# Two graph message-passing layers with layer normalisation and residual sums

A Trainium2 kernel in raw Bass, and a series of changes to it. Each change is traced through the code, then its result is given.

Each supertile holds six groups of 128 edges. In layer 0 the Pool engine gathers four or five groups by indirect DMA, and the tensor engine fetches the rest with one-hot `pick` matmuls whose result the vector engine selects into `z`. The scalar engine scales the rows by edge weight, the tensor engine sums them through a 32-column `onehot` window into `total0_ps`, and the vector engine adds that window to `acc`. Afterwards the scalar and Pool engines stage columns of `acc`, the tensor engine folds them through an identity matmul, and the vector engine writes their sum with `x_sb` to `squares` before the next normalisation and layer 1. Supertiles run in rings of six, and counting semaphores such as `pick_ready`, `picked`, `selected`, `msg0_ready`, `sum0_ready` and `acc0_done` order the engines.

## The inputs

The reference program's inputs, by name, type and shape:

~~~text
x: float32 [12500, 32]
src: int32 [400000]
dst: int32 [400000]
edge_attr_32: float32 [400000, 32]
edge_attr_4: float32 [400000, 4]
edge_weight: float32 [400000]
L1_gnn_W1: float32 [32, 64]
L1_gnn_b1: float32 [64]
L1_gnn_W2: float32 [64, 256]
L1_gnn_b2: float32 [256]
L1_gnn_si_w0: float32 [8, 8]
L1_gnn_si_w1: float32 [8, 8]
~~~

## The kernel

This version passes the check below. Parts that the changes do not touch are left out, as marked.

~~~python
from contextlib import ExitStack
import concourse.bass as bass
from concourse import mybir
P = 128
G = 6
SUP = G * P
HALF = SUP // 2
WIN = 32
R0 = 6
R1 = 6
MUL = 8
D = 4 * MUL
HID = 64
BLK = MUL * MUL
WN = 4 * BLK
PC = 5 * MUL
VEC = 2 * MUL
TILE = MUL * PC + 3 * MUL
C110 = 3 ** -0.5
PEG = 3
PERIOD = 3
EXTRA = 2
SLOTS = PERIOD + EXTRA
BATCH = PERIOD
PE1 = R1 - 1
GB = 7
GT = G - 1
PAIR = 2
JG = 4
EPS = 1e-5
# ... lines 31 to 34 left out
ALU = mybir.AluOpType
ACT = mybir.ActivationFunctionType
AX = mybir.AxisListType.X
def largest_divisor(n, most):
    return max(k for k in range(1, most + 1) if n % k == 0)
def gnn_two_layers(nc, x, src_t, src_pe, src_last, dst_flat, dst_t, ew_t, ft_sh, sh_one, w1_2, b1_2, w2_2, si_mat, iota,
                   rows, ident, stacked, b2_2, marks, out):
    N = x.shape[0]
    T = src_t.shape[1]
    S = T // G
    NP = largest_divisor(N, 125)
    J = N // NP
    GR = J // JG
    GU = largest_divisor(GR, 5)
    CH = GR // GU
    SPP = largest_divisor(S, 125)
    SK = S // SPP
    NPE = src_pe.shape[0]
    KP = largest_divisor(NPE, P)
    KK = NPE // KP
    NWIN = -(-N // WIN)
    AW = NWIN * WIN + WIN
    NC = -(-N // (GB * P))
    KD = NC * GB * D
    DIV_BITS, DIV_BY = 10, 147
# ... lines 60 to 63 left out
    def gathered_by_pool(r):
        return GT - 1 if r % PERIOD < EXTRA else GT
    def first_pick(b, r):
        return b * (R0 // PERIOD * SLOTS) + r // PERIOD * SLOTS + 2 * (r % PERIOD)
    def picks_of(r):
        return G - gathered_by_pool(r)
    def extra_row(b, r):
        return b * (R0 // PERIOD * EXTRA) + r // PERIOD * EXTRA + r % PERIOD
    def on_pe(r):
        return r < PE1
    def nth(b, r):
        return (b - 1) * PE1 + r
    def arrivals(b, r):
        return 16 * (G + b * (GT if on_pe(r) else G))
    def before(b, r, ring, k):
        return b + (r - k) // ring, (r - k) % ring
    with ExitStack() as ctx:
        def sb(name, shape, dt=F32):
            return ctx.enter_context(nc.sbuf_tensor(name, shape, dt))
        def psum(name, shape):
            return ctx.enter_context(nc.psum_tensor(name, shape, F32))
        def sem(name):
            return ctx.enter_context(nc.semaphore(name))
        def sems(name, ring):
            return [sem(f"{name}{r}") for r in range(ring)]
        h0_dram = nc.dram_tensor("h0_table", [N, D], F32).ap()
        h1_dram = nc.dram_tensor("h1_table", [N, D], F32).ap()
        base_dram = nc.dram_tensor("base_table", [S], I32).ap()
        key_dram = nc.dram_tensor("key_table", [NPE, 1, P], F32).ap()
        span_dram = nc.dram_tensor("span_table", [S], I32).ap()
# ... lines 94 to 101 left out
        total1_ps = sc_ps[0:D, 384:384 + WIN]
        fold_ps = w_ps[:].rearrange("p q k n -> p (q k) n")
        total0_ps = [fold_ps[0:D, PEG + 1, 0:WIN], hp_ps[0:D, 0:WIN]]
        hidden_ps = w_ps[:, 1, 2, 0:HALF]
        iota_ps = sc_ps[:, TILE:TILE + WIN]
        rows_ps = sc_ps[:, TILE + WIN:TILE + WIN + GB]
        acc = sb("acc", [D, AW])
        x_sb = sb("x_sb", [NP, J * D])
        big = sb("big", [P, max(J * D, KD)])
        st_sum, st_neg, st_var = (sb(n, [NP, J]) for n in ("st_sum", "st_neg", "st_var"))
        st_std, st_inv = sb("st_std", [NP, J]), st_neg
        st_eps = st_var
        squares = sb("squares", [P, J * D])
        feat = sb("feat", [P, max(GU, R0 + R0 // PERIOD * EXTRA), JG * D])
        prod_flat = sb("prod", [P, 3 * G * TILE])
        stages = [prod_flat[:, at:at + GU * NP].rearrange("p (k n) -> p k n", k=GU) for at in (0, 16 * WN)]
        stage = stages[0]
        idx_all = sb("idx_all", [P, T], I32)
        ew_all = squares[:, 0:T]
        dst_sb = prod_flat[0:SPP, 0:SK * SUP].bitcast(I32)
        key_part = idx_all[0:KP, 2 * R0 * G:2 * R0 * G + KK * P]
        key_group = idx_all[0:KP, 2 * R0 * G + KK * P:2 * R0 * G + 2 * KK * P]
        key_low = key_group.bitcast(F32)
        rel_sb = sb("rel_sb", [P, T])
        base_row, span_row = sb("base_row", [1, S], I32), prod_flat[0:1, 8 * WN:8 * WN + S].bitcast(I32)
        span_max = sb("span_max", [1, 1], I32)
        base_bc = sb("base_bc", [P, S], I32)
        least, most = sb("least", [SPP, SK]), sb("most", [SPP, SK])
        least_i, span_i = sb("least_i", [SPP, SK], I32), sb("span_i", [SPP, SK], I32)
        iota_sb = sb("iota_sb", [P, WIN])
        rows_sb = sb("rows_sb", [P, GB])
        wide_dst, wide_near = sb("wide_dst", [P, G]), sb("wide_near", [P, G])
        id_sb = sb("id_sb", [P, P])
        stacked_sb = sb("stacked_sb", [P, WIN])
        reduced_sb = sb("reduced_sb", [P, 2, MUL, 4])
# ... lines 137 to 149 left out
        def in_spare(first, words):
            return spare_cols[:, first:first + words]
        FT, HD, CF, NR1 = R1 // 2 * (HALF + 2 * G * 4), 2 * HALF, 2 * G * MUL * 5, G * WIN
        ft_sh_sb = in_spare(0, FT).rearrange("p (k n) -> p k n", k=R1 // 2)
        def ft_of(r):
            return ft_sh_sb[(r % 2) * 2 * D:(r % 2 + 1) * 2 * D, r // 2, 0:HALF]
        def sh_of(r):
            first = HALF + (r % 2) * G * 4
            return ft_sh_sb[:, r // 2, first:first + G * 4].rearrange("p (g c) -> p g c", c=4)
# ... lines 159 to 214 left out
        prod_step, msg1_ready, sum1_ready, sum1_reduced, sum1_folded, acc1_done = (
            sem(n) for n in ("prod_step", "msg1_ready", "sum1_ready", "sum1_reduced", "sum1_folded", "acc1_done"))
        def supertiles(eng, ring, body, lag=0, written_out=0):
            full = S // ring - written_out
            for s in range(ring):
                body(0, s, s)
            with eng.Fori(1, full) as b:
                for r in range(ring):
                    body(b, r, None)
            for s in range(full * ring, S + lag):
                body(s // ring, s % ring, s)
        def groups(eng, body):
            for k in range(GU):
                body(k, k, True, 0)
            if GR > GU:
                with eng.Fori(1, GR // GU) as g:
                    for k in range(GU):
                        body(g * GU + k, k, False, g)
        assert JG * D == P and G == 6 and 4 * WN == 1024 and 3 * BATCH > PE1 > BATCH
        def stage_chunk(op, c, js, staged):
            for j in js:
                cols = acc[:, 0:N].rearrange("r (p n j) -> r j n p", p=NP, j=JG)[:, j, c * GU:(c + 1) * GU, :]
                last = op(stages[c % 2][j * D:(j + 1) * D], cols)
            last.then_inc(staged, 1)
        span_ready = sem("span_ready")
        wide_free, wide_in, wide_z = ([sem(f"{n}{layer}") for layer in (0, 1)] for n in ("wide_free", "wide_in", "wide_z"))
        wide_step, wide_hot, wide_sum = ([sem(f"{n}{layer}") for layer in (0, 1)] for n in ("wide_step", "wide_hot", "wide_sum"))
        wide_added = [sem("wide_added0"), sem("wide_added1")]
        wide_partial, wide_reduced = sem("wide_partial"), sem("wide_reduced")
        def in_rows(count):
            even = count // 16 * 16
            return [lot for lot in (slice(0, even), slice(even, count)) if lot.stop > lot.start]
        NR = len(in_rows(NP))
        def if_wide(eng):
            eng.wait_ge(span_ready, 1)
            return eng.If(eng.value_load(span_max[0:1, 0:1], min_val=0, max_val=N - 1) >= WIN)
        block = ctx.enter_context(nc.Block())
        @block.sync
        def _(sp):
            first_cols, rest_cols = slice(0, 2 * R0 * G), slice(2 * R0 * G, T)
            def chunk(c):
                return slice(c * J // CH * D, (c + 1) * J // CH * D)
# ... lines 257 to 263 left out
            def store_features(turn, dram):
                for c in range(CH):
                    sp.wait_ge(h_ready, turn * CH + c + 1)
                    for lot in in_rows(NP):
                        sp.dma_start(dram.rearrange("(p j) d -> p (j d)", p=NP)[lot, chunk(c)], big[lot, chunk(c)]
                                     ).then_inc(h_out, 16)
            store_features(0, h0_dram)
            sp.dma_start(ew_all[:, first_cols], ew_t[:, first_cols]).then_inc(ew_in[0], 16)
            def load_blocks(rows, first, last):
                return sp.dma_start(table[:, first * D:last * D].rearrange("a (k d) -> a k d", d=D),
                                    rows[first * P:last * P].rearrange("(k a) d -> a k d", a=P))
            def load_last_block(rows):
                whole = N // P
                return sp.dma_start(table[0:N - whole * P, whole * D:(whole + 1) * D], rows[whole * P:N])
            def load_tables():
# ... lines 279 to 281 left out
                def load_piece(q):
                    load_blocks(h0_dram, cuts[q], cuts[q + 1]).then_inc(table_in[q // 2], 16)
                sp.wait_ge(h_out, 16 * CH * NR)
                load_piece(0)
                load_piece(1)
# ... lines 287 to 321 left out
            def wide_loads(layer, loads):
                with if_wide(sp):
                    with sp.Fori(0, S) as n:
                        sp.wait_ge(wide_free[layer], n + 1)
                        sp.dma_start(idx[:, 0, :], src_t[:, bass.ds(n * G, G)]).then_inc(wide_in[layer], 16)
                        for to, of in loads:
                            sp.dma_start(to, of[n]).then_inc(wide_in[layer], 16)
                    sp.wait_ge(wide_free[layer], S + 1)
            wide_loads(0, [])
            store_features(1, h1_dram)
            def load1(b, r, s):
                n = b * R1 + r
                if r % 2 == 0:
# ... lines 335 to 340 left out
                    sp.dma_start(ft_sh_sb[:, r // 2, :], ft_sh[pair]).then_inc(ft_in[r // 2], 16)
                def load_keys1(first, at, count):
                    sp.dma_start(key1[:, at:at + count, :], key_dram[bass.ds(first + at, count)].rearrange("s a e -> a s e")
                                 .to_broadcast([P, count, P])).then_inc(keys1_in[at // BATCH], 16)
                at, count = (0, BATCH) if r == R1 - 2 else (BATCH, PE1 - BATCH)
                if r >= R1 - 2 and (s is None or s - r + R1 < S):
                    if s == R1 - 2:
                        sp.wait_ge(turned, GR)
                        sp.wait_ge(h_out, 32 * CH * NR)
                        load_blocks(h1_dram, 0, N // P).then_inc(table1_in, 16)
                        if N % P:
                            load_last_block(h1_dram).then_inc(table1_in, 16)
                    if s is None or s >= R1:
                        sp.wait_ge(pick1_ready, nth(b, 0) + at + count)
                        sp.nop(nofuse=True)
                    load_keys1(n - r + R1, at, count)
# ... lines 357 to 359 left out
            for c in range(CH):
                cols = slice(c * GU * JG * D, (c + 1) * GU * JG * D)
                sp.wait_ge(added[1], (c + 1) * GU)
                for lot in in_rows(NP):
                    sp.dma_start(out.rearrange("(p j) d -> p (j d)", p=NP)[lot, cols], x_sb[lot, cols]).then_inc(res_out, 16)
            sp.wait_ge(res_out, 16 * CH * NR)
        @block.gpsimd
        def _(pool):
            pool.memset(one_sb[:], 1.0).then_inc(ones_set, 1)
            pool.memset(ones_sb[:], 1.0).then_inc(ones_set, 1)
            def gathers(ring, rows, idx_ready, z_in, used, tiles_of):
                def gather(b, r, s):
                    n = b * ring + r
                    pool.wait_ge(idx_ready[r], b + 1)
                    if s is None or s >= ring:
                        pool.nop(nofuse=True)
                        pool.wait_ge(used, n - ring + 1)
                    pool.nop(nofuse=True)
                    for u in range(tiles_of(r, s)):
                        pool.indirect_dma_start(
                            z[:, r, u, :], None, rows,
                            bass.IndirectOffsetOnAxis(ap=idx[:, r, u:u + 1], axis=0)).then_inc(z_in[r], 16)
                return gather
            pool.wait_ge(ones_set, 2)
            pool.nop(nofuse=True)
            pool.wait_ge(h_out, 16 * CH * NR)
            pool.memset(table[:, N // P * D:KD], 0.0).then_inc(table_padded, 1)
            supertiles(pool, R0, gathers(R0, h0_dram, idx0_ready, z0_in, sum0_ready, lambda r, s: gathered_by_pool(r)))
            def wide_gathers(layer, rows, loads):
                with if_wide(pool):
                    with pool.Fori(0, S) as n:
                        pool.wait_ge(wide_in[layer], (n + 1) * 16 * loads)
                        pool.nop(nofuse=True)
                        for u in range(G):
                            pool.indirect_dma_start(
                                z[:, 0, u, :], None, rows,
                                bass.IndirectOffsetOnAxis(ap=idx[:, 0, u:u + 1], axis=0)).then_inc(wide_z[layer], 16)
            wide_gathers(0, h0_dram, 1)
            def pool_stages(layer):
                pool.wait_ge((acc0_done, acc1_done)[layer], S)
                with if_wide(pool):
                    pool.wait_ge(wide_free[layer], S + 1)
                for c in range(CH):
                    if c >= 2:
                        pool.wait_ge(folded[layer], (c - 1) * GU)
                        pool.nop(nofuse=True)
                    stage_chunk(pool.tensor_copy, c, (2, 3), pool_staged[layer])
            pool_stages(0)
            pool.wait_ge(folded[0], GR)
            pool.wait_ge(h_out, 32 * CH * NR)
            pool.nop(nofuse=True)
            def tiles1(r, s):
                return GT if on_pe(r) and (s is None or s >= R1) else G
            supertiles(pool, R1, gathers(R1, h1_dram, idx1_ready, z1_in, msg1_ready, tiles1), written_out=1)
            wide_gathers(1, h1_dram, 3)
            pool_stages(1)
        @block.scalar
        def _(act):
            def deviation(turn, c):
                cols = slice(c * J // CH, (c + 1) * J // CH)
                act.wait_ge(var_ready, turn * CH + c + 1)
                nc.scalar.activation(st_std[:, cols], st_eps[:, cols], ACT.Sqrt).then_inc(std_ready, 1)
            def copy_indices(n, r, ready):
                nc.scalar.activation(idx[:, r, :], idx_all[:, bass.ds(n * G, G)], ACT.Copy).then_inc(ready[r], 1)
            def clear(cols):
                nc.scalar.activation(acc[:, cols], one_sb[0:D].to_broadcast([D, AW // 2]), ACT.Copy, scale=0.0).then_inc(cleared, 1)
            act.wait_ge(ones_set, 2)
            clear(slice(0, AW // 2))
# ... lines 428 to 458 left out
            for t, n in ((w2_sb[:], MUL), (b2_sb, 2 * MUL)):
                cols = t.rearrange("p (i c) -> p i c", i=n)[:, :, 0:MUL]
                nc.scalar.activation(cols, cols, ACT.Copy, scale=C110).then_inc(w2_scaled, 1)
            def weigh(b, r, s):
                n = b * R0 + r
# ... lines 464 to 466 left out
                for u in range(G):
                    if u == gathered_by_pool(r):
                        act.wait_ge(selected, first_pick(b, r) + picks_of(r))
                    last = nc.scalar.activation(z[:, r, u, :], z[:, r, u, :], ACT.Copy,
                                                scale=ew_all[:, bass.ds(n * G + u, 1)])
                last.then_inc(msg0_ready, 1)
                if s == R0 - 1:
                    act.wait_ge(idx_in[1], 16)
                    act.wait_ge(ew_in[1], 16)
                if s is None or s + R0 < S:
                    copy_indices(n + R0, r, idx0_ready)
            supertiles(act, R0, weigh, written_out=1)
            act.wait_ge(acc0_done, S)
            with if_wide(act):
                act.wait_ge(wide_free[0], S + 1)
            for r in range(R1):
                copy_indices(r, r, idx1_ready)
            def copy_column(to, of):
                return nc.scalar.activation(to, of, ACT.Copy)
            for c in range(CH):
                if c >= 2:
                    act.wait_ge(folded[0], (c - 1) * GU)
                stage_chunk(copy_column, c, (0, 1), act_staged[0])
                if c >= 1:
                    deviation(1, c - 1)
            deviation(1, CH - 1)
            def stage_feat(n, k, first, g):
                if k == 0:
                    act.wait_ge(h_ready, g + CH + 1)
                    if not first:
                        act.nop(nofuse=True)
                if not first:
                    act.wait_ge(turned, n - GU + 1)
                    act.nop(nofuse=True)
                nc.scalar.activation(feat[0:NP, k], big[0:NP, bass.ds(n * JG * D, JG * D)], ACT.Copy
                                     ).then_inc(feat_staged, 1)
            def copy_turned(n, k):
                act.wait_ge(turned, n + 1)
                nc.scalar.activation(stage[:, k], fold_ps[:, k, 0:NP], ACT.Copy
                                     ).then_inc(turned_copied, 1)
            def si_copies(n, k, first, g):
                stage_feat(n, k, first, g)
                if not first or k >= 1:
                    copy_turned(n - 1, (k - 1) % GU)
            groups(act, si_copies)
            copy_turned(GR - 1, GU - 1)
            def relu_hidden(q):
                return nc.scalar.activation(hid[:, q], hidden_ps, ACT.Relu, bias=b1_sb[:])
            def scale_rows(n, r, q):
                nc.scalar.activation(scalars[:, q], z[:, r].rearrange("p g (i c) -> p g i c", c=4)[:, :, :, 0], ACT.Copy
                                     ).then_inc(scalars_ready, 1)
                for u in range(G):
                    last = nc.scalar.activation(coef[:, q, u, :, 1:5], z[:, r, u, :].rearrange("p (i c) -> p i c", c=4),
                                                ACT.Copy, scale=sh_of(r)[:, u, 0:1])
                last.then_inc(coef_ready, 1)
            def edge_rows(b, r, s):
                n = b * R1 + r
                def prepare(m, bv, v, t):
# ... lines 525 to 537 left out
                    for u in range(G):
                        last = nc.scalar.activation(near[:, u, :], iota_sb[:], ACT.Abs, scale=-1.0,
                                                    bias=rel_sb[:, bass.ds(m * G + u, 1)])
                    last.then_inc(near_ready, 1)
                    act.wait_ge(near_ready, m + 1)
                    if t is None or t >= R1:
# ... lines 544 to 552 left out
                if s == 1:
                    act.wait_ge(table1_in, 16 * (1 + (N % P > 0)))
                    for half in table_halves:
                        nc.scalar.activation(parts_flat[:, 0, half], table[:, half], ACT.Copy).then_inc(split1_act, 1)
            supertiles(act, R1, edge_rows, written_out=1)
            act.wait_ge(acc1_done, S)
            with if_wide(act):
                with act.Fori(0, S) as n:
                    act.wait_ge(hidpre_ready, n + S + 1)
                    act.nop(nofuse=True)
                    relu_hidden(0).then_inc(hid_ready, 1)
                    act.wait_ge(wide_z[1], (n + 1) * 16 * G)
                    act.nop(nofuse=True)
                    act.wait_ge(wide_in[1], (n + 1) * 48)
                    act.nop(nofuse=True)
                    scale_rows(n + S, 0, 0)
                act.wait_ge(wide_free[1], S + 1)
            for c in range(CH):
                if c >= 2:
                    act.wait_ge(folded[1], (c - 1) * GU)
                    act.nop(nofuse=True)
                stage_chunk(copy_column, c, (0, 1), act_staged[1])
        @block.tensor
        def _(pe):
            def sum0(b, r, s):
                n = b * R0 + r
                if s == 0:
                    pe.wait_ge(split_dve, 2)
                if s is None or s < S:
                    for e in range(picks_of(r)):
                        i, k = first_pick(b, r) + e, (first_pick(0, r) + e) % SLOTS
                        pe.wait_ge(pick_ready, i + 1)
                        if s is None or s >= PERIOD:
                            pe.wait_ge(selected, i - SLOTS + 1)
                        for blk in range(GB):
                            for t in range(2):
                                mm = pe.matmul(fold_ps[:, pick_banks[k], 0:NC * D], pick[:, k, blk, :], parts[:, t, :, blk, :],
                                               start=(blk == 0 and t == 0), stop=(blk == GB - 1 and t == 1))
                        mm.then_inc(picked, 1)
                if r % 2 and (s is None or s >= 5):
                    if s is None or s >= 7:
                        pe.wait_ge(acc0_done, n - 5)
                    for late in (5, 4):
                        v = (r - late) % R0
                        pe.wait_ge(msg0_ready, n - late + 1)
                        for u in range(G):
                            mm = pe.matmul(total0_ps[v % 2], z[:, v, u, :], onehot[:, v, u, :],
                                           start=(u == 0), stop=(u == G - 1))
                        mm.then_inc(sum0_ready, 1)
            supertiles(pe, R0, sum0, lag=4)
            def wide_sums(layer, before, sums):
                with if_wide(pe):
                    with pe.Fori(0, S) as n:
                        before(n)
                        with pe.Fori(0, NWIN) as w:
                            pe.wait_ge(wide_hot[layer], n * NWIN + w + 1)
                            pe.nop(nofuse=True)
                            sums(n * NWIN + w).then_inc(wide_sum[layer], 1)
            def wide_sums0(turn):
                for u in range(G):
                    mm = pe.matmul(total0_ps[0], z[:, 0, u, :], onehot[:, 0, u, :],
                                   start=(u == 0), stop=(u == G - 1))
                return mm
            wide_sums(0, lambda n: None, wide_sums0)
            pe.wait_ge(const_in, 16 * 8)
            def folds(layer):
                for n in range(GR):
                    c, k = n // GU, n % GU
                    pe.wait_ge(act_staged[layer], c + 1)
                    pe.wait_ge(pool_staged[layer], c + 1)
                    if n >= GU:
                        pe.wait_ge(added[layer], n - GU + 1)
                    pe.matmul(fold_ps[0:NP, k, 0:P], stages[c % 2][:, k], id_sb[:], start=True, stop=True
                              ).then_inc(folded[layer], 1)
            folds(0)
            pe.wait_ge(si_scaled, 1)
            pe.wait_ge(ones_set, 2)
            def self_interaction(n, k):
                pe.wait_ge(turned_copied, n + 1)
                pe.matmul(fold_ps[0:NP, k, P:2 * P], stage[:, k], si_sb[:],
                          start=True, stop=True).then_inc(si_done, 1)
            def turn(n, k, first, g):
                pe.wait_ge(feat_staged, n + 1)
                if first:
                    pe.wait_ge(added[0], GR)
                else:
                    pe.wait_ge(si_added, n - GU + 1)
                pe.transpose(fold_ps[:, k, 0:NP], feat[0:NP, k], id_sb[0:NP, 0:NP]).then_inc(turned, 1)
                if not first or k >= 1:
                    self_interaction(n - 1, (k - 1) % GU)
            groups(pe, turn)
            self_interaction(GR - 1, GU - 1)
            def hidden(r):
                rows = slice((r % 2) * 2 * D, (r % 2 + 1) * 2 * D)
                return pe.matmul(hidden_ps, w1_sb[rows, :], ft_of(r), start=True, stop=True)
            halves = [slice(0, HID), slice(HID, P)]
            def weight_bank(q, k):
                return w_ps[:, 0, 2, :] if k == 2 else w_ps[:, q, k, :]
            def bias(q, k, rows):
                pe.matmul(weight_bank(q, k), ones_sb[rows, :], b2_rows[rows, :], start=True, stop=False)
            def tile_weights(q, k, place, rows, column, stop):
                return pe.matmul(weight_bank(q, k)[:, place * WN:(place + 1) * WN], hid[rows, q, column * P:(column + 1) * P],
                                 w2_sb[rows, :], start=False, stop=stop)
# ... lines 656 to 679 left out
            def fold_sums(k):
                return pe.matmul(total1_ps, reduced_sb[:, k].rearrange("p o c -> p (o c)"), stacked_sb[:],
                                 start=True, stop=True)
            def edge_layer(b, r, s):
                n = b * R1 + r
                q = r % 2
                if s == 0:
                    pe.wait_ge(si_added, GR)
                    pe.wait_ge(bias_ready, 1)
                    pe.wait_ge(ft_in[0], 16)
# ... lines 690 to 706 left out
                if on_pe(t) and (s is None or R1 <= s + 2 < S):
# ... lines 708 to 713 left out
                    for blk in range(GB):
                        for p in range(2):
                            mm = pe.matmul(picked_ps, pick[:, t, blk, :], parts[:, p, :, blk, :],
                                           start=(blk == 0 and p == 0), stop=(blk == GB - 1 and p == 1))
                    mm.then_inc(picked1, 1)
                if s is None or s >= 3:
                    pe.wait_ge(sum1_reduced, n - 2)
# ... lines 721 to 738 left out
            def wide_sums1(turn):
                window_sums(0, 0).then_inc(wide_partial, 1)
                pe.wait_ge(wide_reduced, turn + 1)
                pe.nop(nofuse=True)
                return fold_sums(0)
# ... lines 744 to 746 left out
        def _(dve):
            def view(t):
                return t[0:NP, 0:J * D].rearrange("p (j d) -> p j d", d=D)
            per = J // CH
            def chunk_columns(t, c):
                return view(t)[:, c * per:(c + 1) * per, :]
            def chunk_stats(t, c):
                return t[:, c * per:(c + 1) * per]
            def centre(of, turn, c, ready, at):
                dve.wait_ge(ready, at)
                nc.vector.tensor_reduce(chunk_stats(st_sum, c), chunk_columns(of, c), AX, ALU.add).then_inc(norm_step[c], 1)
                dve.wait_ge(norm_step[c], turn * 6 + 1)
# ... lines 759 to 773 left out
            def normalise(turn, c):
                dve.wait_ge(std_ready, turn * CH + c + 1)
                nc.vector.reciprocal(chunk_stats(st_inv, c), chunk_stats(st_std, c)).then_inc(norm_step[c], 1)
                dve.wait_ge(norm_step[c], turn * 6 + 6)
# ... lines 778 to 813 left out
            def split_bias():
                dve.wait_ge(w2_scaled, 2)
                first, second = b2_rest[:, 0], b2_rest[:, 1]
                nc.vector.tensor_copy(b2_rows[:], b2_sb).then_inc(bias_step, 1)
                dve.wait_ge(bias_step, 1)
                nc.vector.tensor_tensor(first, b2_sb, b2_rows[:], ALU.subtract).then_inc(bias_step, 1)
                dve.wait_ge(bias_step, 2)
                nc.vector.tensor_copy(b2_rows[:], first).then_inc(bias_step, 1)
                dve.wait_ge(bias_step, 3)
                nc.vector.tensor_tensor(second, first, b2_rows[:], ALU.subtract).then_inc(bias_step, 1)
                nc.vector.tensor_scalar(b2_sb, b2_sb, marks_sb[:, 0:1], None, ALU.mult).then_inc(bias_step, 1)
                dve.wait_ge(bias_step, 5)
                nc.vector.scalar_tensor_tensor(first, first, marks_sb[:, 1:2], b2_sb, ALU.mult, ALU.add).then_inc(bias_step, 1)
                dve.wait_ge(bias_step, 6)
                nc.vector.scalar_tensor_tensor(b2_rows[:], second, marks_sb[:, 2:3], first, ALU.mult, ALU.add
                                               ).then_inc(bias_ready, 1)
            def tile_columns(t, n):
                return t[:, bass.ds(n * G, G)]
            def one_hots(n, r, slots):
                return nc.vector.tensor_tensor(
                    onehot[:, r], slots.unsqueeze(1).to_broadcast([P, G, WIN]),
                    tile_columns(rel_sb, n).unsqueeze(2).to_broadcast([P, G, WIN]), ALU.is_equal)
            def first_column(n):
                return dve.value_load(base_row[0:1, bass.ds(n, 1)], min_val=0, max_val=N - 1)
            def take_sums(n, s, base, done, total_ps):
                if s is None or s >= 1:
                    dve.wait_ge(done, n)
                at = acc[:, bass.ds(base, WIN)]
                nc.vector.tensor_tensor(at, at, total_ps, ALU.add).then_inc(done, 1)
            def make_picks(b, r, s):
                whole = s is None or s - r % BATCH + BATCH <= S
                dve.wait_ge(keys_in[r // BATCH], b * 32 + (32 if whole else 16))
                for e in range(picks_of(r)):
                    i, k = first_pick(b, r) + e, (first_pick(0, r) + e) % SLOTS
                    if s is None or s >= PERIOD:
                        dve.wait_ge(picked, i - SLOTS + 1)
                    nc.vector.tensor_tensor(pick[:, k], rows_ps.unsqueeze(2).to_broadcast([P, GB, P]),
                                            key[:, R0 + extra_row(0, r) if e else r].unsqueeze(1).to_broadcast([P, GB, P]),
                                            ALU.is_equal).then_inc(pick_ready, 1)
            def select_group(b, r, e):
                i, k = first_pick(b, r) + e, (first_pick(0, r) + e) % SLOTS
                of = extra_row(b, r) + S if e else b * R0 + r
                done = i * 2
                nc.vector.tensor_tensor(group_hot[:], iota_ps[:, 0:NC], group_of[:, bass.ds(of, 1)].to_broadcast([P, NC]),
                                        ALU.is_equal).then_inc(group_step, 1)
                dve.wait_ge(picked, i + 1)
                dve.wait_ge(group_step, done + 1)
                nc.vector.tensor_tensor(group_prod, fold_ps[:, pick_banks[k], 0:NC * D].rearrange("p (c d) -> p d c", d=D),
                                        group_hot[:].unsqueeze(1).to_broadcast([P, D, NC]), ALU.mult
                                        ).then_inc(group_step, 1)
                dve.wait_ge(group_step, done + 2)
                nc.vector.tensor_reduce(z[:, r, GT - e, :], group_prod, AX, ALU.add
                                        ).then_inc(selected, 1)
            def window_slots():
                dve.wait_ge(dstt_in, 16)
                dve.wait_ge(tab_in, 48)
                nc.vector.tensor_tensor(rel_sb[:].rearrange("p (s g) -> p s g", g=G),
                                        rel_sb[:].bitcast(I32).rearrange("p (s g) -> p s g", g=G),
                                        base_bc[:].unsqueeze(2).to_broadcast([P, S, G]),
                                        ALU.subtract).then_inc(rel_ready, 1)
                dve.wait_ge(rel_ready, 1)
            def widest_span():
                nc.vector.tensor_reduce(span_max[:], span_row, AX, ALU.max).then_inc(span_ready, 1)
            def layer0(b, r, s):
                n = b * R0 + r
                if s == 0:
                    dve.wait_ge(consts_ready, 2)
                    dve.wait_ge(groups_cut, 4)
                if s == 0:
                    make_picks(b, r, s)
                if s is None or 3 <= s <= S + 2:
                    bv, v = before(b, r, R0, 3)
                    if s == 3:
                        window_slots()
                    one_hots(n - 3, v, iota_ps)
                    for e in range(picks_of(v)):
                        select_group(bv, v, e)
                if s is None or s + 1 < S:
                    make_picks(*before(b, r, R0, -1), None if s is None else s + 1)
                if s is None or s >= 6:
                    if s == 6:
                        dve.wait_ge(cleared, 2)
                    base = first_column(n - 6)
                    dve.wait_ge(sum0_ready, n - 5)
                    take_sums(n - 6, None if s is None else s - 6, base, acc0_done, total0_ps[r % 2])
                if s == R0 - 1:
                    widest_span()
                    split_bias()
            supertiles(dve, R0, layer0, lag=6, written_out=1)
            def wide_supertiles(layer, before, last_add, total_ps, between=lambda turn: None):
                free, stepped, hot, summed = wide_free[layer], wide_step[layer], wide_hot[layer], wide_sum[layer]
                added = wide_added[layer]
                with if_wide(dve):
                    dve.wait_ge(last_add, S)
                    dve.nop(nofuse=True)
                    dve.engine_nop().then_inc(free, 1)
                    with dve.Fori(0, S) as n:
                        dve.wait_ge(wide_z[layer], (n + 1) * 16 * G)
                        dve.nop(nofuse=True)
                        before(n)
                        rel = tile_columns(rel_sb, n)
                        nc.vector.tensor_scalar(wide_near[:], rel, float(WIN), float(2 * AW), ALU.is_lt, ALU.mult
                                                ).then_inc(stepped, 1)
                        nc.vector.tensor_tensor(wide_dst[:], rel, base_bc[:, bass.ds(n, 1)].to_broadcast([P, G]),
                                                ALU.add).then_inc(stepped, 1)
                        dve.wait_ge(stepped, n * 3 + 2)
                        nc.vector.tensor_tensor(wide_dst[:], wide_dst[:], wide_near[:], ALU.add).then_inc(stepped, 1)
                        dve.wait_ge(stepped, n * 3 + 3)
                        dve.nop(nofuse=True)
                        with dve.Fori(0, NWIN) as w:
                            turn = n * NWIN + w
                            nc.vector.tensor_tensor(
                                onehot[:, 0], iota_sb[:].unsqueeze(1).to_broadcast([P, G, WIN]),
                                wide_dst[:].unsqueeze(2).to_broadcast([P, G, WIN]), ALU.is_equal).then_inc(hot, 1)
                            between(turn)
                            dve.wait_ge(summed, turn + 1)
                            dve.nop(nofuse=True)
                            nc.vector.tensor_scalar(wide_dst[:], wide_dst[:], float(-WIN), None, ALU.add
                                                    ).then_inc(added, 1)
                            at = acc[:, bass.ds(w * WIN, WIN)]
                            nc.vector.tensor_tensor(at, at, total_ps, ALU.add).then_inc(added, 1)
                            dve.wait_ge(added, turn * 2 + 2)
                            dve.nop(nofuse=True)
                        dve.engine_nop().then_inc(free, 1)
            def wide_messages0(n):
                nc.vector.tensor_tensor(z[:, 0], z[:, 0], tile_columns(ew_all, n).unsqueeze(2).to_broadcast([P, G, D]),
                                        ALU.mult)
            wide_supertiles(0, wide_messages0, acc0_done, total0_ps[0])
            def group_columns(t, n):
                return t[0:NP, bass.ds(n * JG * D, JG * D)]
            def add_folded(layer, to, n, k):
                dve.wait_ge(folded[layer], n + 1)
                nc.vector.tensor_tensor(group_columns(to, n), group_columns(x_sb, n), fold_ps[0:NP, k, 0:JG * D],
                                        ALU.add).then_inc(added[layer], 1)
# ... lines 948 to 955 left out
            def add_si(n, k, first, g):
                dve.wait_ge(si_done, n + 1)
                nc.vector.tensor_tensor(group_columns(x_sb, n), group_columns(x_sb, n), fold_ps[0:NP, k, P:P + JG * D],
                                        ALU.add).then_inc(si_added, 1)
            groups(dve, add_si)
            STEPS = 4
            def reduce_sums(k):
                nc.vector.tensor_reduce(reduced_sb[:, k, :, 0], sums_scalar, mybir.AxisListType.XY, ALU.add)
                return nc.vector.tensor_reduce(reduced_sb[:, k, :, 1:4].rearrange("p o m -> p m o"), sums_vector,
                                               AX, ALU.add)
            def products(n, r, q, v, place, select, reduce):
                def step(i):
                    dve.wait_ge(prod_step, n * STEPS + i)
# ... lines 969 to 981 left out
                def scalar_products(wts, tiles):
                    return nc.vector.tensor_tensor(
                        p011[:, tiles], wts[:, :, 2 * MUL:3 * MUL].rearrange("p (g o) i -> p g o i", o=MUL),
                        scalars[:, q, tiles].unsqueeze(2).to_broadcast([P, tiles.stop - tiles.start, MUL, MUL]), ALU.mult)
# ... lines 986 to 1017 left out
            def make_pick1(b, r, s):
# ... lines 1019 to 1021 left out
                if s is None or s + 4 >= 2 * R1:
                    dve.wait_ge(picked1, nth(b, 1) if t == PE1 - 1 else i - PE1 + 1)
                nc.vector.tensor_tensor(pick[:, t], rows_ps.unsqueeze(2).to_broadcast([P, GB, P]),
                                        key1[:, t].unsqueeze(1).to_broadcast([P, GB, P]), ALU.is_equal
# ... lines 1026 to 1045 left out
                def place():
                    if s is None or s >= 3:
                        base.append(first_column(n - 3))
                selects = on_pe((r + 2) % R1) and (s is None or R1 <= s + 2 < S)
                def select():
                    if selects:
                        select_group1(b, r)
# ... lines 1053 to 1073 left out
            def wide_messages1(n):
                dve.wait_ge(wide_in[1], (n + 1) * 48)
                products(n + S, 0, 0, 0, lambda: None, lambda: None, lambda: None)
            def wide_reduce(turn):
                dve.wait_ge(wide_partial, turn + 1)
                dve.nop(nofuse=True)
                reduce_sums(0).then_inc(wide_reduced, 1)
            wide_supertiles(1, wide_messages1, acc1_done, total1_ps, wide_reduce)
            groups(dve, lambda n, k, first, g: add_folded(1, x_sb, n, k))
def kernel(**inputs):
# ... lines 1084 to 1087 left out
    N, E = a["x"].shape[0], a["src"].shape[0]
    S = -(-E // (SUP * R1)) * R1
    spare = S * SUP - E
    def padded(t, last=False):
        more = np.broadcast_to(t[-1:], (spare, *t.shape[1:])) if last else np.zeros((spare, *t.shape[1:]), t.dtype)
        return np.concatenate([t, more])
# ... lines 1094 to 1099 left out
    def by_input(t):
        by_block = t.reshape(-1, 4, MUL, MUL)[:, [3, 0, 1, 2]]
        by_block[:, 2] = by_block[:, 2].swapaxes(1, 2).copy()
        return by_block.transpose(0, 2, 1, 3).reshape(-1, WN)
    w2_2 = np.tile(by_input(a["L1_gnn_W2"]), (2, 1))
    b2_2 = np.tile(by_input(a["L1_gnn_b2"]), (P, 2))
# ... lines 1106 to 1112 left out
    stacked = np.tile(alpha * np.eye(WIN, dtype=np.float32), (P // WIN, 1))
# ... lines 1114 to 1123 left out
    arrays = {
# ... lines 1125 to 1133 left out
        "iota": np.tile(np.arange(WIN, dtype=np.float32), (P, 1)),
# ... lines 1135 to 1140 left out
    for name, v in arrays.items():
        v = np.ascontiguousarray(v)
        sent[f"in_{name}"] = v
        args.append(nc.dram_tensor(f"in_{name}", v.shape, mybir.dt.from_np(v.dtype), kind="ExternalInput").ap())
    args.append(nc.dram_tensor("out_0", (N, D), F32, kind="ExternalOutput").ap())
# ... lines 1146 to 1149 left out
~~~

## The check

Each version is built for the chip and then run in the instruction-level simulator with its race detector on. The run must end, and the outputs must be finite and agree with the reference within bounds. A version can fail by a data race (a PSUM bank conflict among them), a semaphore race, a deadlock, NaN or inf, wrong values, a read of memory that it has not written, or a refusal by the build. The simulator fills memory that was never written with NaN and refuses most reads of bytes that still belong to an earlier tile.

## Change 1, to the kernel above

~~~diff
--- before.py
+++ after.py
@@ -589,16 +589,15 @@
                                 mm = pe.matmul(fold_ps[:, pick_banks[k], 0:NC * D], pick[:, k, blk, :], parts[:, t, :, blk, :],
                                                start=(blk == 0 and t == 0), stop=(blk == GB - 1 and t == 1))
                         mm.then_inc(picked, 1)
-                if r % 2 and (s is None or s >= 5):
-                    if s is None or s >= 7:
+                if s is None or s >= 4:
+                    v = (r - 4) % R0
+                    pe.wait_ge(msg0_ready, n - 3)
+                    if s is None or s >= 6:
                         pe.wait_ge(acc0_done, n - 5)
-                    for late in (5, 4):
-                        v = (r - late) % R0
-                        pe.wait_ge(msg0_ready, n - late + 1)
-                        for u in range(G):
-                            mm = pe.matmul(total0_ps[v % 2], z[:, v, u, :], onehot[:, v, u, :],
-                                           start=(u == 0), stop=(u == G - 1))
-                        mm.then_inc(sum0_ready, 1)
+                    for u in range(G):
+                        mm = pe.matmul(total0_ps[v % 2], z[:, v, u, :], onehot[:, v, u, :],
+                                       start=(u == 0), stop=(u == G - 1))
+                    mm.then_inc(sum0_ready, 1)
             supertiles(pe, R0, sum0, lag=4)
             def wide_sums(layer, before, sums):
                 with if_wide(pe):
~~~

The tensor engine's `sum0` now sums one supertile per round, four rounds late, instead of two supertiles on each odd round. Two things are to be checked: whether the wait on `acc0_done` for `n - 5` keeps each `total0_ps` half from being overwritten before `take_sums` has read it, and whether `msg0_ready` at `n - 3` covers both the `z` and the `onehot` that the matmuls read.

Round n sums supertile n - 4 into `total0_ps[v % 2]`. The ring is 6, so v and n share parity, and the half was last filled for supertile n - 6, in round n - 2. Its reader, `nc.vector.tensor_tensor(at, at, total_ps, ALU.add).then_inc(done, 1)`, raises `acc0_done` itself, so count n - 5 means supertiles 0 to n - 6 have been read. Rounds 4 and 5 are each half's first use; the wait starts at round 6. It needs DVE round n, which needs nothing later than PE round n - 2, so no circle forms.

`weigh` raises `msg0_ready` once per supertile, after scaling `z`, so n - 3 covers supertile n - 4. Ahead of that increment ACT waits for `selected` at `first_pick(b, r) + picks_of(r)`. On DVE, `one_hots(n - 3, v, iota_ps)` precedes the `select_group` instructions that raise it, two of them behind `group_step` waits. The old code relied on the same chain, with the same `msg0_ready` count for each supertile, so `onehot` is covered as before.

Verdict: it passes the check.

Result: the version passed the check.

## Change 2, on top of change 1

~~~diff
--- before.py
+++ after.py
@@ -114,8 +114,7 @@
         squares = sb("squares", [P, J * D])
         feat = sb("feat", [P, max(GU, R0 + R0 // PERIOD * EXTRA), JG * D])
         prod_flat = sb("prod", [P, 3 * G * TILE])
-        stages = [prod_flat[:, at:at + GU * NP].rearrange("p (k n) -> p k n", k=GU) for at in (0, 16 * WN)]
-        stage = stages[0]
+        stage = prod_flat[:, 0:GU * NP].rearrange("p (k n) -> p k n", k=GU)
         idx_all = sb("idx_all", [P, T], I32)
         ew_all = squares[:, 0:T]
         dst_sb = prod_flat[0:SPP, 0:SK * SUP].bitcast(I32)
@@ -231,10 +230,10 @@
                     for k in range(GU):
                         body(g * GU + k, k, False, g)
         assert JG * D == P and G == 6 and 4 * WN == 1024 and 3 * BATCH > PE1 > BATCH
-        def stage_chunk(op, c, js, staged):
+        def stage_columns(op, n, k, js, staged):
             for j in js:
-                cols = acc[:, 0:N].rearrange("r (p n j) -> r j n p", p=NP, j=JG)[:, j, c * GU:(c + 1) * GU, :]
-                last = op(stages[c % 2][j * D:(j + 1) * D], cols)
+                col = acc[:, 0:N].rearrange("r (p j) -> r j p", p=NP)[:, bass.ds(n * JG + j, 1), :]
+                last = op(stage[j * D:(j + 1) * D, k:k + 1], col)
             last.then_inc(staged, 1)
         span_ready = sem("span_ready")
         wide_free, wide_in, wide_z = ([sem(f"{n}{layer}") for layer in (0, 1)] for n in ("wide_free", "wide_in", "wide_z"))
@@ -399,11 +398,12 @@
                 pool.wait_ge((acc0_done, acc1_done)[layer], S)
                 with if_wide(pool):
                     pool.wait_ge(wide_free[layer], S + 1)
-                for c in range(CH):
-                    if c >= 2:
-                        pool.wait_ge(folded[layer], (c - 1) * GU)
+                def stage_share(n, k, first, g):
+                    if not first:
+                        pool.wait_ge(folded[layer], n - GU + 1)
                         pool.nop(nofuse=True)
-                    stage_chunk(pool.tensor_copy, c, (2, 3), pool_staged[layer])
+                    stage_columns(pool.tensor_copy, n, k, (2, 3), pool_staged[layer])
+                groups(pool, stage_share)
             pool_stages(0)
             pool.wait_ge(folded[0], GR)
             pool.wait_ge(h_out, 32 * CH * NR)
@@ -483,12 +483,12 @@
                 copy_indices(r, r, idx1_ready)
             def copy_column(to, of):
                 return nc.scalar.activation(to, of, ACT.Copy)
-            for c in range(CH):
-                if c >= 2:
-                    act.wait_ge(folded[0], (c - 1) * GU)
-                stage_chunk(copy_column, c, (0, 1), act_staged[0])
-                if c >= 1:
-                    deviation(1, c - 1)
+            for n in range(GR):
+                if n >= GU:
+                    act.wait_ge(folded[0], n - GU + 1)
+                stage_columns(copy_column, n, n % GU, (0, 1), act_staged[0])
+                if n % GU == GU - 1 and n >= GU:
+                    deviation(1, n // GU - 1)
             deviation(1, CH - 1)
             def stage_feat(n, k, first, g):
                 if k == 0:
@@ -567,11 +567,12 @@
                     act.nop(nofuse=True)
                     scale_rows(n + S, 0, 0)
                 act.wait_ge(wide_free[1], S + 1)
-            for c in range(CH):
-                if c >= 2:
-                    act.wait_ge(folded[1], (c - 1) * GU)
+            def stage_share(n, k, first, g):
+                if not first:
+                    act.wait_ge(folded[1], n - GU + 1)
                     act.nop(nofuse=True)
-                stage_chunk(copy_column, c, (0, 1), act_staged[1])
+                stage_columns(copy_column, n, k, (0, 1), act_staged[1])
+            groups(act, stage_share)
         @block.tensor
         def _(pe):
             def sum0(b, r, s):
@@ -615,14 +616,14 @@
             wide_sums(0, lambda n: None, wide_sums0)
             pe.wait_ge(const_in, 16 * 8)
             def folds(layer):
-                for n in range(GR):
-                    c, k = n // GU, n % GU
-                    pe.wait_ge(act_staged[layer], c + 1)
-                    pe.wait_ge(pool_staged[layer], c + 1)
-                    if n >= GU:
+                def fold(n, k, first, g):
+                    pe.wait_ge(act_staged[layer], n + 1)
+                    pe.wait_ge(pool_staged[layer], n + 1)
+                    if not first:
                         pe.wait_ge(added[layer], n - GU + 1)
-                    pe.matmul(fold_ps[0:NP, k, 0:P], stages[c % 2][:, k], id_sb[:], start=True, stop=True
+                    pe.matmul(fold_ps[0:NP, k, 0:P], stage[:, k], id_sb[:], start=True, stop=True
                               ).then_inc(folded[layer], 1)
+                groups(pe, fold)
             folds(0)
             pe.wait_ge(si_scaled, 1)
             pe.wait_ge(ones_set, 2)
~~~

The two chunk-wide staging buffers become one `stage`, filled, folded and signalled group by group through `stage_columns`. Two things are to be checked: whether the `folded` waits keep slot `k` of `stage` intact until the fold of group `n - GU` has read it, and whether `deviation(1, n // GU - 1)` stands where its `var_ready` wait can be met without holding up staging that the vector engine needs.

Slot `stage[:, k]` has two writers: ACT fills partitions 0 to 63 (j of 0 and 1, D of 32) and Pool fills 64 to 127. Its reader is the fold matmul, which raises `folded` once per group. From group GU on, both writers wait for `folded` at n - GU + 1, which is the fold of group n - GU, the slot's previous holder. Each `stage_columns` call raises its counter once, so GR increments meet the waits for n + 1. Slot k is never overwritten before its fold.

With c = n // GU, ACT calls `deviation(1, n // GU - 1)` after the last group of chunk c, when (c + 1) * GU groups are staged. The `var_ready` count CH + c belongs to chunk c - 1, and `centre` reduces J // CH = GU * JG columns, which are that chunk's GU groups. Their folds need staging only up to c * GU, and between groups Pool waits on `folded` alone. ACT holds back only groups from (c + 1) * GU on, the same ones that the old loop held back at this call, so the wait can be met.

Verdict: it passes the check.

Result: the version passed the check.

## Change 3, on top of change 2

~~~diff
--- before.py
+++ after.py
@@ -114,7 +114,8 @@
         squares = sb("squares", [P, J * D])
         feat = sb("feat", [P, max(GU, R0 + R0 // PERIOD * EXTRA), JG * D])
         prod_flat = sb("prod", [P, 3 * G * TILE])
-        stage = prod_flat[:, 0:GU * NP].rearrange("p (k n) -> p k n", k=GU)
+        stages = [prod_flat[:, at:at + GU * NP].rearrange("p (k n) -> p k n", k=GU) for at in (0, 16 * WN)]
+        stage = stages[0]
         idx_all = sb("idx_all", [P, T], I32)
         ew_all = squares[:, 0:T]
         dst_sb = prod_flat[0:SPP, 0:SK * SUP].bitcast(I32)
@@ -879,7 +880,7 @@
                 if s == 0:
                     dve.wait_ge(consts_ready, 2)
                     dve.wait_ge(groups_cut, 4)
-                if s == 0:
+                if s is None or s < S:
                     make_picks(b, r, s)
                 if s is None or 3 <= s <= S + 2:
                     bv, v = before(b, r, R0, 3)
@@ -888,18 +889,16 @@
                     one_hots(n - 3, v, iota_ps)
                     for e in range(picks_of(v)):
                         select_group(bv, v, e)
-                if s is None or s + 1 < S:
-                    make_picks(*before(b, r, R0, -1), None if s is None else s + 1)
-                if s is None or s >= 6:
-                    if s == 6:
+                if s is None or s >= 5:
+                    if s == 5:
                         dve.wait_ge(cleared, 2)
-                    base = first_column(n - 6)
-                    dve.wait_ge(sum0_ready, n - 5)
-                    take_sums(n - 6, None if s is None else s - 6, base, acc0_done, total0_ps[r % 2])
+                    base = first_column(n - 5)
+                    dve.wait_ge(sum0_ready, n - 4)
+                    take_sums(n - 5, None if s is None else s - 5, base, acc0_done, total0_ps[(r - 5) % 2])
                 if s == R0 - 1:
                     widest_span()
                     split_bias()
-            supertiles(dve, R0, layer0, lag=6, written_out=1)
+            supertiles(dve, R0, layer0, lag=5)
             def wide_supertiles(layer, before, last_add, total_ps, between=lambda turn: None):
                 free, stepped, hot, summed = wide_free[layer], wide_step[layer], wide_hot[layer], wide_sum[layer]
                 added = wide_added[layer]
~~~

In `layer0`, picks are made in their own round, sums are taken five rounds late, and no final ring is written out; `stages` is defined again. Two things are to be checked: whether `make_picks`, `picked` and `selected` let the vector and tensor engines advance without waiting on each other in a circle, and whether `take_sums` reads the `total0_ps` half that `sum0_ready` at `n - 4` vouches for.

DVE round n opens with `make_picks` for supertile n. Pick i waits for `picked` at i - 4, and pick i - 5 belongs to supertile n - 3, which PE picks in round n - 3. `select_group` for n - 3 needs the same PE round, and `take_sums` for n - 5 needs PE round n - 1. PE round n in turn needs `pick_ready` and `selected` from DVE round n, both raised ahead of its `take_sums`, and, from DVE round n - 1, `acc0_done` at n - 5 and, through ACT, `msg0_ready` at n - 3. Every dependence points to an earlier step, so no circle exists. The loop ends at round S - 1 and the guard `s < S` stops the tail, so each supertile is picked once.

`sum0` fills `total0_ps[v % 2]` with v = (n - 5) % 6 for supertile n - 5, and 6 is even, so `total0_ps[(r - 5) % 2]` is that half. `sum0_ready` at n - 4 counts supertiles 0 to n - 5. The half is next written in PE round n + 1, behind `acc0_done` at n - 4, which this `take_sums` raises. `stages` only names slices; `stage` keeps its bytes.

Verdict: it passes the check.

Result: the version passed the check.
